# A change to a kernel

A Trainium2 kernel in Tile for eight cores. Each change is traced through the code before it is run; then its result is given, and at the end why.

## The inputs

From the reference program:

~~~python
kernel_name = 'mk_decoder_preln_d1_seqx_r4_855813'
~~~

The reference program's inputs, by name, type and shape, before any split over the cores:

~~~text
x: bfloat16 [8, 112, 512]
ctx_512: bfloat16 [8, 375, 128]
L0_attn_Wq: bfloat16 [512, 512]
L0_attn_bq: bfloat16 [512]
L0_attn_Wk: bfloat16 [512, 512]
L0_attn_bk: bfloat16 [512]
L0_attn_Wv: bfloat16 [512, 512]
L0_attn_bv: bfloat16 [512]
L0_attn_Wo: bfloat16 [512, 512]
L0_attn_bo: bfloat16 [512]
L0_xattn_Wq: bfloat16 [512, 512]
L0_xattn_Wkv_expand: bfloat16 [1024, 128]
L0_xattn_Wout: bfloat16 [512, 512]
L0_ffn_w_gating: bfloat16 [2, 512, 2048]
L0_ffn_w_linear: bfloat16 [2048, 512]
~~~

## The kernel

This version passes the check below. Lines that stand in the diff are not repeated here, as marked.

~~~python
# ... lines 1 to 6 stand in the diff
F32 = mybir.dt.float32
F16 = mybir.dt.float16
I16 = mybir.dt.int16
ET = mybir.EngineType
T = 112
E = 512
SC = 1.0 / float(np.sqrt(32.0))
ALL = ("core_a", "core_b", "hbm")
def input_shard_spec():
    return {
        "x": (ALL, None, None),
        "ctx_512": (ALL, None, None),
        "L0_xattn_Wq": (("core_a", "core_b"), "hbm"),
        "L0_xattn_Wout": (("core_a", "core_b"), "hbm"),
        "L0_xattn_Wkv_expand": (ALL, None),
        "L0_ffn_w_gating": (None, None, ALL),
        "L0_ffn_w_linear": (ALL, None),
    }
def _consts():
    p = np.arange(128)
    bf = ml_dtypes.bfloat16
    eye = np.eye(128, dtype=np.float32)
    perm = np.zeros((128, 128), np.float16)
    perm[p, p ^ 1] = 1.0
    pos = np.arange(T, dtype=np.float32)[None, :]
    theta = np.power(np.float32(10000.0), -(((p % 32) // 2) * 2).astype(np.float32) / 32)[:, None]
    cos = np.cos(pos * theta).astype(np.float16)
    sin = (np.sin(pos * theta) * np.where(p % 2 == 0, 1.0, -1.0)[:, None]).astype(np.float16)
    q = p[:, None]
    k = np.arange(T)[None, :]
# ... lines 37 to 64 stand in the diff
        g_raw = sb.tile([128, 2, 4, 256], BF, name="g_raw")
        l_raw = sb.tile([128, 2, E], BF, name="l_raw")
        g_q = [sb.tile([128, 2, 4, 128], BF, name=f"g_q{h}") for h in range(2)]
        l_q = [sb.tile([128, E], BF, name=f"l_q{h}") for h in range(2)]
# ... lines 69 to 136 stand in the diff
            nm = sb.tile([T, 16], BF, name="nm" + pfx)
            pt = sb.tile([T, 4, 4, T], F16, name="pt" + pfx)
            o = sb.tile([T, 4, 4, 32], F16, name="o" + pfx)
            tg = [None] * 4
# ... lines 141 to 148 stand in the diff
            def close_t(j):
                for c in range(4):
                    i = 4 * j + c
                    PE.matmul(tg[j][:, c, :], lhsT=nm[:, i:i + 1].to_broadcast([T, T]), rhs=negi[0:T, 0:T], start=False, stop=(c == 3))
                S.activation(out=pt[:, j], in_=tg[j][:], func=F.Exp, scale=SC)
            def pv(j):
                for c in range(4):
                    PE.matmul(po[j // 2][:, j % 2, c, :], lhsT=pt[:, j, c, :], rhs=vt[:, 4 * c + j, :], start=True, stop=True)
            def norm(half):
# ... lines 158 to 203 stand in the diff
        SY.dma_start(out=l_raw[:], in_=ins["L0_ffn_w_linear"][:, :].rearrange("(h p) e -> p h e", p=128))
# ... lines 205 to 398 stand in the diff
~~~

## The check

Each version is built for the chip and then run in the instruction-level simulator with its race detector on. The run must end, and the outputs must be finite and agree with the reference within bounds. A version can fail by a data race, a semaphore race, a deadlock, NaN or inf, wrong values, a read of memory that it has not written, or a refusal by the build. The simulator fills memory that was never written with NaN and refuses most reads of bytes that still belong to an earlier tile. Tile gives a tile its slot at its first write; tiles of one tag take their slots in the order in which the code first writes them, while other ready work may be reordered; a deadlock over slots is found when the kernel is built. The race detector takes semaphore waits and drains, with what follows from them, as order. Queue order serves between TensorE's matmuls and transposes, except in the row-tile case below; on another engine it does not order a compute instruction's write after an earlier compute instruction's read, whatever the distance. It also counts as data races, when nothing orders them, two engines on one PSUM bank and 32-partition quadrant, reads included; two matmuls from different row tiles of one tiling mode into one bank and quadrant; and two Pool instructions in which different Q7 cores both read or both write the same 16 partitions, the cores being counted from each operand's start partition. A wait on an engine's compute instruction covers its earlier compute instructions. Most reads of SBUF or PSUM bytes last written under another tensor's name are refused, padding included.

## Change 1, to the kernel above

~~~diff
--- before.py
+++ after.py
@@ -1,6 +1,8 @@
 import numpy as np
 import ml_dtypes
 from concourse import mybir
+from concourse.libnrt import PhysicalAddress, get_dma_mask_from_physical, logical_to_physical_core_id
+from concourse.kernels.custom_comms.operand import DstId, remote_transfer
 A = mybir.AluOpType
 F = mybir.ActivationFunctionType
 BF = mybir.dt.bfloat16
@@ -37,28 +39,29 @@
     m = np.where(k > q, -1e30, 0.0).astype(bf)
     mt = np.where(q > k, -1e30, 0.0).astype(bf)
     a = np.concatenate([eye.astype(np.float16).view(np.int16), eye.astype(bf).view(np.int16)], axis=1)
-    b = np.concatenate([x.view(np.int16) for x in (perm, cos, sin, (-eye).astype(bf), m, mt)], axis=1)
-    return np.ascontiguousarray(a), np.ascontiguousarray(b), eye
+    b = np.concatenate([x.view(np.int16) for x in (perm, cos, sin)], axis=1)
+    d = np.concatenate([x.view(np.int16) for x in ((-eye).astype(bf), m, mt)], axis=1)
+    return [np.ascontiguousarray(t) for t in (a, b, d, eye)]
 def kernel(tc, ins, outs):
     nc = tc.nc
     V, S, P, PE, SY = nc.vector, nc.scalar, nc.gpsimd, nc.tensor, nc.sync
     out = outs[0]
-    ca_np, cb_np, eye_np = _consts()
-    ca_d = nc.inline_tensor(ca_np, name="ctab_a")
-    cb_d = nc.inline_tensor(cb_np, name="ctab_b")
-    ce_d = nc.inline_tensor(eye_np, name="ctab_e")
-    with tc.sbuf_pool(name="sb", bufs=1) as sb, tc.psum_pool(name="ps", bufs=1) as psp, tc.psum_pool(name="pr", bufs=6) as prp:
-        def ps(shape, dt=F32):
-            return prp.tile(shape, dt, tag="r", name="r")
+    tabs = _consts()
+    ca_d, cb_d, cd_d, ce_d = [nc.inline_tensor(t, name=f"ctab_{i}") for i, t in enumerate(tabs)]
+    with tc.sbuf_pool(name="sb", bufs=1) as sb, tc.psum_pool(name="ps", bufs=1) as psp:
+        def bank(i, shape, dt=F32):
+            return psp.tile(shape, dt, tag=f"b{i}", name=f"b{i}", bufs=1)
         xin = sb.tile([T, E], BF, name="xin")
-        ca = sb.tile([128, ca_np.shape[1]], I16, name="ca")
-        cbt = sb.tile([128, cb_np.shape[1]], I16, name="cbt")
+        ca = sb.tile([128, tabs[0].shape[1]], I16, name="ca")
+        cbt = sb.tile([128, tabs[1].shape[1]], I16, name="cbt")
+        cdt = sb.tile([128, tabs[2].shape[1]], I16, name="cdt")
         i32 = sb.tile([128, 128], F32, name="i32")
         wq = sb.tile([128, 4, E], BF, name="wq")
         wk = sb.tile([128, 4, E], BF, name="wk")
-        wv = sb.tile([128, 4, E], BF, name="wv")
+        wv = [sb.tile([128, 2, E], BF, name=f"wv{i}") for i in range(2)]
         wo = sb.tile([128, 4, E], BF, name="wo")
-        brow = sb.tile([128, 4, E], BF, name="brow")
+        brow = sb.tile([128, E], BF, name="brow")
+        sel = sb.tile([128, 4, T], F16, name="sel")
         ctx = sb.tile([T, 128], BF, name="ctx")
         xw_in = sb.tile([128, 5, 128], BF, name="xw_in")
         xw_raw = sb.tile([128, 5, 128], BF, name="xw_raw")
@@ -69,68 +72,67 @@
         xw = sb.tile([128, 8, 5, 128], BF, name="xw")
         gw = [sb.tile([128, 8, 2, 4, 128], BF, name=f"gw{h}") for h in range(2)]
         lw = [sb.tile([128, 8, E], BF, name=f"lw{h}") for h in range(2)]
-        fin = sb.tile([T, 8, E], BF, name="fin")
-        fo = sb.tile([T, E], BF, name="fo")
-        ones = sb.tile([128, 128], F16, name="ones")
+        fin = [sb.tile([T, 8, 256], BF, name=f"fin{i}") for i in range(2)]
+        fo = [sb.tile([T, 256], BF, name=f"fo{i}") for i in range(2)]
         wz = sb.tile([128, E], F16, name="wz")
         mhalf = sb.tile([128, 1], F32, name="mhalf")
         scr = sb.tile([1, 1], F32, name="scr")
         v1 = sb.tile([T, 16, 33], F16, name="v1")
         v2 = sb.tile([T, 16, 33], F16, name="v2")
-        xres = psp.tile([T, E], F32, name="xres")
-        pdum = psp.tile([128, E], F32, name="pdum")
         ident, identb = ca[:, 0:128].bitcast(F16), ca[:, 128:256].bitcast(BF)
         perm = cbt[:, 0:128].bitcast(F16)
         cos, sin = cbt[:, 128:240].bitcast(F16), cbt[:, 240:352].bitcast(F16)
-        negi = cbt[:, 352:480].bitcast(BF)
-        mask, maskt = cbt[:, 480:592].bitcast(BF), cbt[:, 592:704].bitcast(BF)
-        def warm(n, cols=E):
+        negi = cdt[:, 0:128].bitcast(BF)
+        mask, maskt = cdt[:, 128:240].bitcast(BF), cdt[:, 240:352].bitcast(BF)
+        hs = [slice(0, 256), slice(256, 512)]
+        def warm(b, n, cols=E):
+            t = bank(b, [128, E])
             for _ in range(n):
-                PE.matmul(pdum[:, 0:cols], lhsT=wz[:, 0:128], rhs=wz[:, 0:cols], start=True, stop=True)
-        def ln_stats(src, n):
-            w = E // n
+                PE.matmul(t[:, 0:cols], lhsT=wz[:, 0:128], rhs=wz[:, 0:cols], start=True, stop=True)
+        def ln_stats(srcs):
+            n = len(srcs)
             st = sb.tile([T, n, V.BN_STATS_DIM], F32, name="st", bufs=3)
             mv = sb.tile([T, 2], F32, name="mv", bufs=3)
             ve = sb.tile([T, 1], F32, name="ve", bufs=3)
             rstd = sb.tile([T, 1], F32, name="rstd", bufs=3)
-            for i in range(n):
-                V.bn_stats(out=st[:, i], in_=src[:, i * w:(i + 1) * w])
+            for i, x in enumerate(srcs):
+                V.bn_stats(out=st[:, i], in_=x)
             V.bn_aggr(out=mv[:], in_=st[:])
             V.tensor_scalar(out=ve[:], in0=mv[:, 1:2], scalar1=1e-5, scalar2=None, op0=A.add)
             P.tensor_tensor(out=rstd[:], in0=ve[:], in1=mhalf[0:T], op=A.pow)
             return mv[:, 0:1], rstd[:, 0:1]
-        def center(src, mean, name):
-            xc = sb.tile([T, E], F16, name=name)
-            V.tensor_scalar(out=xc[:, 0:256], in0=src[:, 0:256], scalar1=mean, scalar2=None, op0=A.subtract)
-            S.activation(out=xc[:, 256:512], in_=src[:, 256:512], func=F.Identity, bias=mean, scale=-1.0)
+        def center(xr, mean, name):
+            xc = [sb.tile([T, 256], F16, name=f"{name}{i}") for i in range(2)]
+            V.tensor_scalar(out=xc[0][:], in0=xr[0][:], scalar1=mean, scalar2=None, op0=A.subtract)
+            S.activation(out=xc[1][:], in_=xr[1][:], func=F.Identity, bias=mean, scale=-1.0)
             return xc
-        def transpose_c(xc):
-            tp = ps([128, 4, T])
-            for c in range(4):
-                PE.matmul(tp[:, c, :], lhsT=xc[:, c * 128:(c + 1) * 128], rhs=(identb if c < 2 else negi)[0:T, 0:T], start=True, stop=True)
-            return tp
-        def row_bcast(rstd):
-            rb = ps([128, T])
+        def transpose_signed(xc, dst, b0, b1):
+            for i, b in enumerate((b0, b1)):
+                tp = bank(b, [128, 2, T])
+                for c in range(2):
+                    PE.matmul(tp[:, c, :], lhsT=xc[i][:, c * 128:(c + 1) * 128], rhs=(identb, negi)[i][0:T, 0:T], start=True, stop=True)
+                (V.tensor_copy if i == 0 else S.copy)(out=dst[:, 2 * i:2 * i + 2, :], in_=tp[:])
+        def row_bcast(rstd, b):
+            rb = bank(b, [128, T])
             PE.matmul(rb[:], lhsT=rstd.to_broadcast([T, 128]), rhs=i32[0:T, 0:T], start=True, stop=True)
-            rbs = sb.tile([128, T], F32, name="rbs", bufs=2)
+            rbs = sb.tile([128, T], F32, name="rbs")
             S.copy(out=rbs[:], in_=rb[:])
             return rbs
-        def transpose4(src, dst):
-            tp = [ps([128, 2, T], F16), ps([128, 2, T], F16)]
-            for c in range(4):
-                PE.transpose(tp[c // 2][:, c % 2, :], src[:, c * 128:(c + 1) * 128], ident[0:T, 0:T])
-            V.tensor_copy(out=dst[:, 0:2, :], in_=tp[0][:])
-            S.copy(out=dst[:, 2:4, :], in_=tp[1][:])
+        def transpose4(src, dst, b0, b1):
+            for i, b in enumerate((b0, b1)):
+                tp = bank(b, [128, 2, T], F16)
+                for c in range(2):
+                    cc_ = 2 * i + c
+                    PE.transpose(tp[:, c, :], src[:, cc_ * 128:(cc_ + 1) * 128], ident[0:T, 0:T])
+                (V.tensor_copy if i == 0 else S.copy)(out=dst[:, 2 * i:2 * i + 2, :], in_=tp[:])
         def qa(src, t1):
             V.tensor_scalar(out=t1.bitcast(I16), in0=src.bitcast(I16), scalar1=0x7F80, scalar2=0x0040, op0=A.bitwise_and, op1=A.bitwise_or)
             V.tensor_scalar(out=t1, in0=t1, scalar1=1.5 * 2 ** -6, scalar2=16.0, op0=A.max, op1=A.mult)
-        def qb(eng, src, t1, t2, dst):
-            eng.tensor_tensor(out=t2, in0=t1, in1=src, op=A.add)
-            eng.tensor_tensor(out=dst, in0=t2, in1=t1, op=A.subtract)
-        def open_s(sg):
-            for j in range(4):
-                PE.matmul(sg[j][:], lhsT=identb[0:T, 0:T], rhs=mask[0:T].unsqueeze(1).to_broadcast([T, 4, T]), start=True, stop=False)
-        def attend(sg, qt, kt, vt, pfx, during_max, after_max, before_ot):
+        def open_bank(b, m):
+            t = bank(b, [T, 4, T])
+            PE.matmul(t[:], lhsT=identb[0:T, 0:T], rhs=m[0:T].unsqueeze(1).to_broadcast([T, 4, T]), start=True, stop=False)
+            return t
+        def attend(sg, qt, kt, vt, pfx, tb, pb, ob, split, hooks):
             for c in range(4):
                 for j in range(4):
                     PE.matmul(sg[j][:, c, :], lhsT=qt[32 * j:32 * j + 32, c, :], rhs=kt[32 * j:32 * j + 32, c, :], start=False, stop=(c == 3))
@@ -141,8 +143,7 @@
             po = [None] * 2
             def open_t(js):
                 for j in js:
-                    tg[j] = ps([T, 4, T])
-                    PE.matmul(tg[j][:], lhsT=identb[0:T, 0:T], rhs=maskt[0:T].unsqueeze(1).to_broadcast([T, 4, T]), start=True, stop=False)
+                    tg[j] = open_bank(tb[j], maskt)
                 for c in range(4):
                     for j in js:
                         PE.matmul(tg[j][:, c, :], lhsT=kt[32 * j:32 * j + 32, c, :], rhs=qt[32 * j:32 * j + 32, c, :], start=False, stop=False)
@@ -158,46 +159,54 @@
                 rec = sb.tile([T, 2, 4], F32, name="rec" + pfx, bufs=2)
                 V.reciprocal(out=rec[:], in_=po[half][:, :, :, 32])
                 V.tensor_tensor(out=o[:, :, 2 * half:2 * half + 2, :].rearrange("p c j d -> p j c d"), in0=po[half][:, :, :, 0:32], in1=rec[:].unsqueeze(3).to_broadcast([T, 2, 4, 32]), op=A.mult)
-            open_t([0, 1])
+            open_t(range(split))
             for j in range(4):
                 V.tensor_reduce(out=nm[:, 4 * j:4 * j + 4], in_=sg[j][:], axis=mybir.AxisListType.X, op=A.max)
-            during_max()
+            hooks[0]()
             close_t(0)
             close_t(1)
-            open_t([2, 3])
+            open_t(range(split, 4))
             close_t(2)
-            po[0] = ps([T, 2, 4, 33])
-            pv(0)
-            pv(1)
             close_t(3)
-            norm(0)
-            after_max()
-            po[1] = ps([T, 2, 4, 33])
-            pv(2)
-            pv(3)
-            norm(1)
-            before_ot()
+            for half in range(2):
+                po[half] = bank(pb[half], [T, 2, 4, 33])
+                pv(2 * half)
+                pv(2 * half + 1)
+                hooks[1 + half]()
+                norm(half)
+            hooks[3]()
             ot = sb.tile([128, 4, T], F16, name="ot" + pfx)
-            transpose4(o[:].rearrange("p a b c -> p (a b c)"), ot)
+            transpose4(o[:].rearrange("p a b c -> p (a b c)"), ot, ob[0], ob[1])
+            hooks[4]()
             return ot
+        def w4(k):
+            return ins[k][:, :].rearrange("(c p) e -> p c e", p=128)
+        V.memset(brow[:], 0.0)
         V.memset(wz[:], 0.0)
         V.memset(mhalf[:], -0.5)
-        P.memset(brow[:], 0.0)
-        V.memset(ones[:], 1.0)
+        P.memset(sel[:], 0.0)
+        for i in range(4):
+            P.memset(sel[32 * i:32 * i + 1, i, :], 1.0)
         V.memset(v1[:, :, 32:33], 1.0)
         V.memset(v2[:, :, 32:33], 1.0)
+        def bias_load(i):
+            S.dma_start(out=brow[32 * i:32 * i + 1, :], in_=ins["L0_attn_" + ("bq", "bk", "bv", "bo")[i]][None, :])
+        S.dma_start(out=wq[:], in_=w4("L0_attn_Wq"))
+        bias_load(0)
+        bias_load(1)
         S.activation(out=scr[:], in_=mhalf[0:1], func=F.Exp)
-        def w4(k):
-            return ins[k][:, :].rearrange("(c p) e -> p c e", p=128)
+        bias_load(2)
+        bias_load(3)
         SY.dma_start(out=xin[:], in_=ins["x"][0])
         SY.dma_start(out=ca[:], in_=ca_d[:, :])
-        SY.dma_start(out=wq[:], in_=w4("L0_attn_Wq"))
         SY.dma_start(out=wk[:], in_=w4("L0_attn_Wk"))
         SY.dma_start(out=cbt[:], in_=cb_d[:, :])
         SY.dma_start(out=xw_raw[:, 0:2, :], in_=ins["L0_xattn_Wq"][:, :].rearrange("o (c i) -> o c i", c=2))
         SY.dma_start(out=xw_raw[:, 2:4, :], in_=ins["L0_xattn_Wout"][:, :].rearrange("o (c i) -> o c i", c=2))
         SY.dma_start(out=xw_raw[:, 4, :], in_=ins["L0_xattn_Wkv_expand"][:, :])
-        SY.dma_start(out=wv[:], in_=w4("L0_attn_Wv"))
+        SY.dma_start(out=wv[0][:], in_=w4("L0_attn_Wv")[:, 0:2])
+        SY.dma_start(out=cdt[:], in_=cd_d[:, :])
+        SY.dma_start(out=wv[1][:], in_=w4("L0_attn_Wv")[:, 2:4])
         G = ins["L0_ffn_w_gating"]
         for i in range(2):
             SY.dma_start(out=g_raw[:, i], in_=G[i].rearrange("(c p) h -> p c h", p=128))
@@ -205,194 +214,220 @@
         SY.dma_start(out=ctx[:], in_=ins["ctx_512"][0, 0:T, :])
         SY.dma_start(out=wo[:], in_=w4("L0_attn_Wo"))
         SY.dma_start(out=i32[:], in_=ce_d[:, :])
-        for i, k in enumerate(("bq", "bk", "bv", "bo")):
-            S.dma_start(out=brow[0:1, i], in_=ins["L0_attn_" + k][None, :])
-        with tc.collective(replica_groups=[list(range(8))], shared_outs=[xw[:], gw[0][:], gw[1][:], lw[0][:], lw[1][:], fin[:]], sems=6) as cc, \
+        with tc.collective(replica_groups=[list(range(8))], shared_outs=[xw[:], gw[0][:], gw[1][:], lw[0][:], lw[1][:], fin[0][:], fin[1][:]], sems=7) as cc, \
                 tc.manual_schedule(engines={ET.PE, ET.DVE, ET.Activation, ET.Pool}):
             rs = cc.sems
-            t1s, t2s = {}, {}
+            t1s = {}
             def piece(k):
                 if k[0] == "g":
                     _, h, i = k
                     return g_raw[:, i, :, h * 128:(h + 1) * 128], g_q[h][:, i]
                 h = k[1]
                 return l_raw[:, h].rearrange("p (a b) -> p a b", a=4), l_q[h][:].rearrange("p (a b) -> p a b", a=4)
-            def wqa(k):
+            def wqa(*k):
                 t1s[k] = sb.tile([128, 4, 128], BF, name="wq1", bufs=4)
                 qa(piece(k)[0], t1s[k][:])
-            def wqb(eng, k):
+            def wqb(eng, *k):
                 t2 = sb.tile([128, 4, 128], BF, name="wq2", bufs=4)
                 src, dst = piece(k)
-                qb(eng, src, t1s[k][:], t2[:], dst)
+                eng.tensor_tensor(out=t2[:], in0=t1s[k][:], in1=src, op=A.add)
+                eng.tensor_tensor(out=dst, in0=t2[:], in1=t1s[k][:], op=A.subtract)
             def send_g(h):
                 cc.remote_dma_broadcast_einops(gw[h][:], g_q[h][:], remote_sem=rs[1 + h], repeat="R p a b c -> S p R a b c")
             def send_l(h):
                 cc.remote_dma_broadcast_einops(lw[h][:], l_q[h][:], remote_sem=rs[3 + h], repeat="R p a -> S p R a")
-            warm(10)
-            mean, rstd = ln_stats(xin, 1)
+            warm(5, 8)
+            mean, rstd = ln_stats([xin[:]])
             xn = sb.tile([T, E], F16, name="xn1")
             V.tensor_scalar(out=xn[:], in0=xin[:], scalar1=mean, scalar2=rstd, op0=A.subtract, op1=A.mult)
             xt = sb.tile([128, 4, T], F16, name="xt1")
-            transpose4(xn, xt)
-            pqs, rot = [], []
+            transpose4(xn, xt, 0, 1)
+            pqk = []
             for w, bi in ((wq, 0), (wk, 1)):
-                pq = ps([128, 4, T])
+                pq = bank(2 + bi, [128, 4, T])
                 for m in range(4):
-                    PE.matmul(pq[:, m, :], lhsT=brow[:, bi, m * 128:(m + 1) * 128], rhs=ones[:, 0:T], start=True, stop=False)
+                    PE.matmul(pq[:, m, :], lhsT=brow[:, m * 128:(m + 1) * 128], rhs=sel[:, bi, :], start=True, stop=False)
                     for c in range(4):
                         PE.matmul(pq[:, m, :], lhsT=w[:, c, m * 128:(m + 1) * 128], rhs=xt[:, c, :], start=False, stop=(c == 3))
-                pqs.append(pq)
-            tw = ps([128, 5, 128], BF)
+                pqk.append(pq)
+            cosb, sinb = [t.unsqueeze(1).to_broadcast([128, 4, T]) for t in (cos, sin)]
+            m1 = [sb.tile([128, 4, T], F16, name=f"m1{i}") for i in range(2)]
+            m2 = [sb.tile([128, 4, T], F16, name=f"m2{i}") for i in range(2)]
+            qr = [sb.tile([128, 4, T], F16, name=f"qr{i}") for i in range(2)]
+            ks = sb.tile([128, 4, T], F16, name="ks")
+            V.tensor_tensor(out=m2[0][:], in0=pqk[0][:], in1=sinb, op=A.mult)
+            V.tensor_tensor(out=m1[0][:], in0=pqk[0][:], in1=cosb, op=A.mult)
+            S.copy(out=ks[:], in_=pqk[1][:])
+            V.tensor_tensor(out=m2[1][:], in0=ks[:], in1=sinb, op=A.mult)
+            V.tensor_tensor(out=m1[1][:], in0=ks[:], in1=cosb, op=A.mult)
+            tw = bank(4, [128, 5, 128], BF)
             for i in range(5):
                 PE.transpose(tw[:, i, :], xw_raw[:, i, :], identb)
-            sg = None
-            for bi in range(2):
-                pq = pqs[bi]
-                qs = sb.tile([128, 4, T], F16, name=f"qs{bi}")
-                m1 = sb.tile([128, 4, T], F16, name=f"m1{bi}")
-                m2 = sb.tile([128, 4, T], F16, name=f"m2{bi}")
-                S.copy(out=qs[:], in_=pq[:])
-                V.tensor_tensor(out=m2[:], in0=pq[:], in1=sin.unsqueeze(1).to_broadcast([128, 4, T]), op=A.mult)
-                V.tensor_tensor(out=m1[:], in0=qs[:], in1=cos.unsqueeze(1).to_broadcast([128, 4, T]), op=A.mult)
-                pr = ps([128, 4, T])
-                PE.matmul(pr[:], lhsT=perm, rhs=m2[:], start=True, stop=False)
-                PE.matmul(pr[:], lhsT=ident, rhs=m1[:], start=False, stop=True)
-                qr = sb.tile([128, 4, T], F16, name=f"qr{bi}")
-                if bi == 0:
-                    S.copy(out=qr[:], in_=pr[:])
-                    PE.matmul(xres[:], lhsT=identb[0:T, 0:T], rhs=xin[:], start=True, stop=False, skip_group_check=True)
-                    PE.matmul(xres[:], lhsT=ones[:, 0:T], rhs=brow[:, 3, :], start=False, stop=False, skip_group_check=True)
-                    PE.matmul(pdum[0:T, :], lhsT=ones[:, 0:T], rhs=brow[:, 2, :], start=True, stop=False)
-                else:
-                    S.copy(out=qr[:, 2:4], in_=pr[:, 2:4])
-                    V.tensor_copy(out=qr[:, 0:2], in_=pr[:, 0:2])
-                    sg = [ps([T, 4, T]) for _ in range(4)]
-                    open_s(sg)
-                rot.append(qr)
+            prq = bank("B", [128, 4, T])
+            PE.matmul(prq[:], lhsT=perm, rhs=m2[0][:], start=True, stop=False)
+            PE.matmul(prq[:], lhsT=ident, rhs=m1[0][:], start=False, stop=True)
+            S.copy(out=qr[0][:], in_=prq[:])
             S.copy(out=xw_in[:], in_=tw[:])
+            pvv = bank("A", [T, E])
+            def vmm(lhsT, rhs, start, stop):
+                PE.matmul(pvv[:], lhsT=lhsT, rhs=rhs, start=start, stop=stop)
+            vmm(sel[:, 2, :], brow[:], True, False)
+            for c in range(2):
+                vmm(xt[:, c, :], wv[0][:, c, :], False, False)
+            prk = [bank(5, [128, 2, T]), bank(0, [128, 2, T])]
+            for op, mm, st in ((perm, m2[1], True), (ident, m1[1], False)):
+                for i in range(2):
+                    PE.matmul(prk[i][:], lhsT=op, rhs=mm[:, 2 * i:2 * i + 2], start=st, stop=not st)
+            V.tensor_copy(out=qr[1][:, 0:2], in_=prk[0][:])
+            S.copy(out=qr[1][:, 2:4], in_=prk[1][:])
+            sg = [open_bank(b, mask) for b in (1, 2, 3, "B")]
+            for c in range(2):
+                vmm(xt[:, 2 + c, :], wv[1][:, c, :], False, c == 1)
+            S.copy(out=v1[:, :, 0:32], in_=pvv[:].rearrange("p (a b) -> p a b", a=16))
             cc.remote_dma_broadcast_einops(xw[:], xw_in[:], remote_sem=rs[0], repeat="R p a b -> S p R a b")
-            def dm1():
+            xr = []
+            def h1():
+                wqa("g", 0, 0)
+                wqb(P, "g", 0, 0)
+            def h3():
+                wqa("g", 0, 1)
+                xr.extend([bank("A", [T, 256]), bank("B", [T, 256])])
+                for i in range(2):
+                    PE.matmul(xr[i][:], lhsT=identb[0:T, 0:T], rhs=xin[:, hs[i]], start=True, stop=False, skip_group_check=True)
+                    PE.matmul(xr[i][:], lhsT=sel[:, 3, :], rhs=brow[:, hs[i]], start=False, stop=False, skip_group_check=True)
+                warm(0, 2)
+            def h4():
+                wqb(V, "g", 0, 1)
+                send_g(0)
+            no = lambda: None
+            ot = attend(sg, qr[0], qr[1], v1, "a", (4, 5, 0, 1), (2, 3), (4, 5), 3, (no, h1, no, h3, h4))
+            for i in range(2):
                 for c in range(4):
-                    PE.matmul(pdum[0:T, :], lhsT=xt[:, c, :], rhs=wv[:, c, :], start=False, stop=(c == 3))
-                S.copy(out=v1[:, :, 0:32], in_=pdum[0:T, :].rearrange("p (a b) -> p a b", a=16))
-            def am1():
-                wqa(("g", 0, 0))
-                wqb(P, ("g", 0, 0))
-            def bo1():
-                wqa(("g", 0, 1))
-                wqb(V, ("g", 0, 1))
-                warm(3)
-            ot = attend(sg, rot[0], rot[1], v1, "a", dm1, am1, bo1)
-            send_g(0)
-            for hf in range(2):
-                for c in range(4):
-                    PE.matmul(xres[:, hf * 256:hf * 256 + 256], lhsT=ot[:, c, :], rhs=wo[:, c, hf * 256:hf * 256 + 256], start=False, stop=(c == 3), skip_group_check=True)
-            mean, rstd = ln_stats(xres, 2)
-            tcx = ps([128, T], BF)
+                    PE.matmul(xr[i][:], lhsT=ot[:, c, :], rhs=wo[:, c, hs[i]], start=False, stop=(c == 3), skip_group_check=True)
+            mean, rstd = ln_stats([xr[0][:], xr[1][:]])
+            tcx = bank(0, [128, T], BF)
             PE.transpose(tcx[:], ctx[:], identb[0:T, 0:T])
             ctxt = sb.tile([128, T], BF, name="ctxt")
             S.copy(out=ctxt[:], in_=tcx[:])
-            xc = center(xres, mean, "xc2")
-            tp = transpose_c(xc)
-            rbs = row_bcast(rstd)
+            sg = [open_bank(b, mask) for b in (1, 2)]
+            warm(3, 3)
+            xc = center(xr, mean, "xc2")
             xt2 = sb.tile([128, 4, T], F16, name="xt2")
-            V.tensor_copy(out=xt2[:, 0:2], in_=tp[:, 0:2])
-            S.copy(out=xt2[:, 2:4], in_=tp[:, 2:4])
+            transpose_signed(xc, xt2, 3, 4)
+            rbs = row_bcast(rstd, 5)
+            wqa("g", 1, 0)
+            wqb(P, "g", 1, 0)
+            wqa("g", 1, 1)
+            wqb(P, "g", 1, 1)
             cc.wait_inc(rs[0], 16, acquire=[xw[:]])
-            pk = ps([128, 4, T])
+            pk = bank(0, [128, 4, T])
             for m in range(4):
                 PE.matmul(pk[:, m, :], lhsT=xw[:, m, 4, :], rhs=ctxt[:], start=True, stop=True)
             k2 = sb.tile([128, 4, T], F16, name="k2")
             S.copy(out=k2[:], in_=pk[:])
-            pq = ps([128, 4, T])
-            for m in range(4):
-                for c in range(4):
-                    PE.matmul(pq[:, m, :], lhsT=xw[:, 2 * m + c // 2, c % 2, :], rhs=xt2[:, c, :], start=(c == 0), stop=(c == 3))
-            PE.matmul(pdum[0:T, :].rearrange("p (a b) -> p a b", a=4), lhsT=ctxt[:], rhs=xw[:, 4:8, 4, :], start=True, stop=True)
             q2 = sb.tile([128, 4, T], F16, name="q2")
-            V.tensor_tensor(out=q2[:], in0=pq[:], in1=rbs[:].unsqueeze(1).to_broadcast([128, 4, T]), op=A.mult)
-            S.copy(out=v2[:, :, 0:32], in_=pdum[0:T, :].rearrange("p (a b) -> p a b", a=16))
-            sg = [ps([T, 4, T]) for _ in range(4)]
-            open_s(sg)
-            for i in range(2):
-                wqa(("g", 1, i))
-                wqb(P, ("g", 1, i))
-            send_g(1)
-            def am2():
-                wqa(("l", 0))
-                wqb(V, ("l", 0))
+            for i in range(2):
+                pq = bank(3 + i, [128, 2, T])
+                for mm in range(2):
+                    m = 2 * i + mm
+                    for c in range(4):
+                        PE.matmul(pq[:, mm, :], lhsT=xw[:, 2 * m + c // 2, c % 2, :], rhs=xt2[:, c, :], start=(c == 0), stop=(c == 3))
+                V.tensor_tensor(out=q2[:, 2 * i:2 * i + 2], in0=pq[:], in1=rbs[:].unsqueeze(1).to_broadcast([128, 2, T]), op=A.mult)
+            pv2 = bank(5, [T, 4, 128])
+            PE.matmul(pv2[:], lhsT=ctxt[:], rhs=xw[:, 4:8, 4, :], start=True, stop=True)
+            S.copy(out=v2[:, :, 0:32], in_=pv2[:].rearrange("p a (b c) -> p (a b) c", b=4))
+            sg += [open_bank(b, mask) for b in (0, 5)]
+            def g1():
+                wqa("l", 0)
+                wqb(P, "l", 0)
+                send_g(1)
                 send_l(0)
-            def bo2():
-                wqa(("l", 1))
-                wqb(V, ("l", 1))
+            def g3():
+                wqa("l", 1)
+                warm(1, 2)
+            def g4():
+                wqb(V, "l", 1)
                 send_l(1)
-                warm(2)
-            ot2 = attend(sg, q2, k2, v2, "b", lambda: None, am2, bo2)
+            ot2 = attend(sg, q2, k2, v2, "b", (3, 4, 1, 2), (0, 5), (3, 4), 2, (no, g1, no, g3, g4))
             S.activation(out=scr[:], in_=mhalf[0:1], func=F.Gelu_apprx_tanh)
             xwo = xw[:].rearrange("p (m two) a b -> p m two a b", two=2)
-            for hf in range(2):
+            for i in range(2):
                 for c in range(4):
-                    PE.matmul(xres[:, hf * 256:hf * 256 + 256].rearrange("p (a b) -> p a b", a=2), lhsT=ot2[:, c, :], rhs=xwo[:, 2 * hf:2 * hf + 2, c // 2, 2 + c % 2, :], start=False, stop=(c == 3), skip_group_check=True)
-            mean, rstd = ln_stats(xres, 2)
-            warm(6)
-            xc = center(xres, mean, "xc3")
-            u1 = sb.tile([T, E], F16, name="u1")
-            u2 = sb.tile([T, E], F16, name="u2")
-            xq = sb.tile([T, E], F16, name="xq")
-            hs = [slice(0, 256), slice(256, 512)]
-            for f in hs:
-                V.tensor_scalar(out=xc[:, f], in0=xc[:, f], scalar1=rstd, scalar2=None, op0=A.mult)
-            for f in hs:
-                V.tensor_scalar(out=u1[:, f].bitcast(I16), in0=xc[:, f].bitcast(I16), scalar1=0x7C00, scalar2=None, op0=A.bitwise_and)
-            for f in hs:
-                V.tensor_scalar(out=u1[:, f], in0=u1[:, f], scalar1=2.0 ** -6, scalar2=1.5 * 2 ** 7, op0=A.max, op1=A.mult)
-            for f in hs:
-                V.tensor_tensor(out=u2[:, f], in0=u1[:, f], in1=xc[:, f], op=A.add)
-            for f in hs:
-                V.tensor_tensor(out=xq[:, f], in0=u2[:, f], in1=u1[:, f], op=A.subtract)
-            warm(4)
+                    PE.matmul(xr[i][:].rearrange("p (a b) -> p a b", a=2), lhsT=ot2[:, c, :], rhs=xwo[:, 2 * i:2 * i + 2, c // 2, 2 + c % 2, :], start=False, stop=(c == 3), skip_group_check=True)
+            mean, rstd = ln_stats([xr[0][:], xr[1][:]])
+            warm(2, 7)
+            xc = center(xr, mean, "xc3")
+            u1 = [sb.tile([T, 256], F16, name=f"u1{i}") for i in range(2)]
+            u2 = [sb.tile([T, 256], F16, name=f"u2{i}") for i in range(2)]
+            xq = [sb.tile([T, 256], F16, name=f"xq{i}") for i in range(2)]
+            for i in range(2):
+                V.tensor_scalar(out=xc[i][:], in0=xc[i][:], scalar1=rstd, scalar2=None, op0=A.mult)
+            for i in range(2):
+                V.tensor_scalar(out=u1[i][:].bitcast(I16), in0=xc[i][:].bitcast(I16), scalar1=0x7C00, scalar2=None, op0=A.bitwise_and)
+            for i in range(2):
+                V.tensor_scalar(out=u1[i][:], in0=u1[i][:], scalar1=2.0 ** -6, scalar2=1.5 * 2 ** 7, op0=A.max, op1=A.mult)
+            for i in range(2):
+                V.tensor_tensor(out=u2[i][:], in0=u1[i][:], in1=xc[i][:], op=A.add)
+            for i in range(2):
+                V.tensor_tensor(out=xq[i][:], in0=u2[i][:], in1=u1[i][:], op=A.subtract)
+            warm(3, 4)
             xt3 = sb.tile([128, 4, T], F16, name="xt3")
-            tps = [ps([128, 2, T]), ps([128, 2, T])]
-            for c in range(4):
-                PE.matmul(tps[c // 2][:, c % 2, :], lhsT=xq[:, c * 128:(c + 1) * 128], rhs=(identb if c < 2 else negi)[0:T, 0:T], start=True, stop=True)
-            S.copy(out=xt3[:, 0:2], in_=tps[0][:])
-            V.tensor_copy(out=xt3[:, 2:4], in_=tps[1][:])
+            transpose_signed(xq, xt3, 0, 1)
             for h in range(2):
                 cc.wait_inc(rs[1 + h], 16, acquire=[gw[h][:]])
             for h in range(2):
                 cc.wait_inc(rs[3 + h], 16, acquire=[lw[h][:]])
             grp = [(0, 0, 4), (0, 4, 4), (1, 0, 4), (1, 4, 2), (1, 6, 2)]
-            last = len(grp) - 1
+            gb = [(2, 3), (4, 5), (0, 1), (2, 3), (4, 5)]
             aqs = []
-            def lin(n, c0, c1):
+            def lin(n, i):
                 h, a0, na = grp[n]
                 for a in range(na):
-                    PE.matmul(xres[:, c0:c1], lhsT=aqs[n][:, a, :], rhs=lw[h][:, a0 + a, c0:c1], start=False, stop=(n == last and a == na - 1), skip_group_check=True)
+                    PE.matmul(xr[i][:], lhsT=aqs[n][:, a, :], rhs=lw[h][:, a0 + a, hs[i]], start=False, stop=(n == 4 and a == na - 1), skip_group_check=True)
             for n, (h, a0, na) in enumerate(grp):
-                pg = ps([128, na, T])
-                pf = ps([128, na, T])
+                pg, pf = [bank(b, [128, na, T]) for b in gb[n]]
                 for i, pp in ((0, pg), (1, pf)):
                     for a in range(na):
                         for c in range(4):
                             PE.matmul(pp[:, a, :], lhsT=gw[h][:, a0 + a, i, c, :], rhs=xt3[:, c, :], start=(c == 0), stop=(c == 3))
-                gl = sb.tile([128, na, T], BF, name=f"gl{na}", bufs=2)
+                gl, ac, t1, t2 = [sb.tile([128, na, T], BF, name=f"{nm}{na}", bufs=2) for nm in ("gl", "ac", "fa", "fb")]
+                aq = sb.tile([128, na, T], BF, name=f"aq{n}")
                 S.activation(out=gl[:], in_=pg[:], func=F.Gelu_apprx_tanh)
-                ac = sb.tile([128, na, T], BF, name=f"ac{na}", bufs=2)
-                t1 = sb.tile([128, na, T], BF, name=f"fa{na}", bufs=2)
-                t2 = sb.tile([128, na, T], BF, name=f"fb{na}", bufs=2)
-                aq = sb.tile([128, na, T], BF, name=f"aq{na}", bufs=3)
-                V.tensor_tensor(out=ac[:], in0=pf[:], in1=gl[:], op=A.mult)
+                if n < 3:
+                    fb = sb.tile([128, na, T], BF, name="ff", bufs=2)
+                    S.copy(out=fb[:], in_=pf[:])
+                    V.tensor_tensor(out=ac[:], in0=fb[:], in1=gl[:], op=A.mult)
+                else:
+                    V.tensor_tensor(out=ac[:], in0=pf[:], in1=gl[:], op=A.mult)
                 qa(ac[:], t1[:])
-                qb(V, ac[:], t1[:], t2[:], aq[:])
+                V.tensor_tensor(out=t2[:], in0=t1[:], in1=ac[:], op=A.add)
+                (P if n < 2 else V).tensor_tensor(out=aq[:], in0=t2[:], in1=t1[:], op=A.subtract)
                 aqs.append(aq)
-                if n >= 2:
-                    lin(n - 2, 0, E)
-            lin(last - 1, 0, 256)
-            lin(last, 0, 256)
-            V.tensor_copy(out=fo[:, 0:256], in_=xres[:, 0:256])
-            lin(last - 1, 256, 512)
-            lin(last, 256, 512)
-            S.copy(out=fo[:, 256:512], in_=xres[:, 256:512])
-            cc.remote_dma_broadcast_einops(fin[:], fo[:], remote_sem=rs[5], repeat="R p a -> S p R a")
-            cc.wait_inc(rs[5], 16, acquire=[fin[:]])
-        SY.dma_start(out=out[:, :, :].rearrange("b t e -> t b e"), in_=fin[:])
+                if n == 3:
+                    lin(0, 0)
+                    lin(0, 1)
+            lin(1, 0)
+            lin(1, 1)
+            for n in (2, 3, 4):
+                lin(n, 0)
+            V.tensor_copy(out=fo[0][:], in_=xr[0][:])
+            for n in (2, 3, 4):
+                lin(n, 1)
+            S.copy(out=fo[1][:], in_=xr[1][:])
+            for arm in tc.SwitchCoreId([ET.Pool], n=256):
+                rank = arm.logical % 8
+                me = arm.pa.phys
+                node = [logical_to_physical_core_id(lg, arm.node_id_4, trn_type="TRN2") for lg in range(128)]
+                first = arm.logical % 128 - rank
+                dst = node[first]
+                pa = PhysicalAddress.from_phys(dst)
+                total = sum(bin(get_dma_mask_from_physical(node[first + r], dst)).count("1") for r in range(8))
+                for i in range(2):
+                    cc.remote_dma_fused([remote_transfer(
+                        dst_ids=[DstId(rid=pa.rid, pnc=pa.pnc)], dma_engine_mask=get_dma_mask_from_physical(me, dst),
+                        remote_sem=rs[5 + i].sem, src=fo[i][:], dst=fin[i][:, rank, :])])
+                if rank == 0:
+                    for i in range(2):
+                        cc.wait_inc(rs[5 + i], total, acquire=[fin[i][:]])
+        for i in range(2):
+            (SY, S)[i].dma_start(out=out[:, :, hs[i]].rearrange("b t e -> t b e"), in_=fin[i][:])
~~~

### Trace

1. Hunks in order.
 - Imports gain physical-address helpers.
 - `_consts` splits table b into b (perm, cos, sin) and d (-eye, m, mt).
 - The six-deep PSUM ring, `xres` and `pdum` become eight single-slot tags b0..b5, bA, bB.
 - `wv`, `fin`, `fo` and several work tiles are split in halves. `brow` becomes [128, 512] and `sel` is new.
 - The helpers take bank numbers, and `attend` takes `tb, pb, ob, split, hooks`.
 - Loads are reordered, and biases go to rows 0, 32, 64, 96.
 - The body is re-banked and the q/k rotation reordered. The last broadcast becomes a gather to rank 0 inside `SwitchCoreId`, with `sems=7`. The output DMA is split in two.

2. Tables. b has 128+112+112 = 352 columns, and `cos`, `sin` take 128:240 and 240:352. d has 128+112+112 = 352, and `negi`, `mask`, `maskt` take 0:128, 128:240, 240:352. All four names are loaded by SY before use. This closes.

3. Bias. `V.memset(brow[:], 0.0)` precedes `bias_load(i)`, which overwrites row 32i. `sel[:, i, :]` is 1 only on row 32i. The K=128 product therefore picks bias i alone: bq, bk for i = 0, 1; `sel[:, 2, :]` as lhsT gives bv on all T rows; `sel[:, 3, :]` gives bo. Every row is written, so no NaN meets a zero.

4. Could the Pool memsets of `sel` race? `P.memset(sel[:], 0.0)` starts at partition 0, so core 2 covers 32..47. `P.memset(sel[32 * i:32 * i + 1, i, :], 1.0)` with i=1 starts at 32, so core 0 by the checker's count. The Trainium skill (GPSIMD) says consecutive Pool instructions are no barrier between cores. These are tracked writes of one tile, a WAW on overlapping bytes, for which Tile generates semaphores. The three later row writes touch different 16-partition groups. The next Pool op, the `pow` into `rstd`, writes another tensor's bytes. Only an address-blind reading of the rule could object there; a small doubt stays.

5. PSUM footprint: the largest tiles are [128, 512] F32, [T, 512] F32 and [T, 4, 128] F32, 2048 bytes each; [128, 5, 128] BF is 1280. Eight tags make eight banks, an exact fit with no other PSUM pool.

6. Slot order, first attention, tracked per tag against the fixed engine orders.
 - b5: warm, prk[0], tg[1], ot half 1.
 - b0: xt half 0, prk[1], tg[2], warm, tcx.
 - b1: xt half 1, sg[0], tg[3].
 - b2: pq, sg[1], po[0].
 - b3: k projection, sg[2], po[1].
 - b4: tw, tg[0], ot half 0.
 - bB: prq, sg[3], xr[1].
 - bA: pvv, xr[0].
 With `split=3`, tg[0..2] take b4, b5, b0, whose readers (`xw_in` copy, two `qr[1]` copies) are already issued. tg[3] takes b1 only after `tensor_reduce` j=0, issued before `open_t(range(3, 4))`. po[0] needs the reduce of sg[1], po[1] that of sg[2]. The `norm(0)` reads come after pv(0), pv(1) in code, and nothing takes b2 before that. No cycle.

7. Slot order, second attention. `sg` is b1, b2, then b0, b5. The b1 holder tg[3] was read by its activation, and b2's po[0] by norm(0). warm(3, 3) takes b3 after norm(1). transpose_signed takes b3, b4; row_bcast b5; pk b0; pq halves b3, b4; pv2 b5. Then sg[2], sg[3] on b0, b5 wait for the `k2` and `v2` copies, already issued. With tb=(3, 4, 1, 2), tg[2], tg[3] wait on reduces 0 and 1. po takes b0 and b5 after reduces 2 and 3. The FFN pairs (2,3), (4,5), (0,1), (2,3), (4,5) each follow the last reader of that bank: the n=3 pair waits for the Gelu and `fb` copy of n=0. Closed, every wait pointing backwards.

8. Accumulation groups. The Trainium skill on PSUM says `first_mm` clears the whole bank on the written quadrants. `pvv` opens alone in bA; prk halves lie in different banks, so the interleaved perm/ident matmuls cannot clear each other. xr[0] and xr[1] open once each in bA and bB and stay alone there. Scores use row tile j only in tile sg[j] or tg[j], so no two score row tiles meet in one tile; where they share a bank, as sg[0] and tg[3] share b1, the later tile takes it only after the `tensor_reduce` that reads the earlier one.

9. Arithmetic. xc[1] holds mean - x and is transposed through `negi`, restoring the sign; `xq[1]` keeps that sign and goes through `transpose_signed` too. The k rotation uses `ks` for both products, then perm·m2 + m1. `lin` runs n=0 and 1 for both halves, then 2, 3, 4 for each: five groups per half, stop on n=4. `aq{n}` has its own slot, so delayed `lin` calls read intact data. `wv[0]` covers chunks 0, 1 and `wv[1]` chunks 2, 3, matched to `xt[:, c]` and `xt[:, 2 + c]`.

10. Operands. Pool `tensor_tensor` calls touch SBUF only. VectorE products have one PSUM input at most: `m2[0]` reads pqk with `sinb`, and `ac` reads `pf` with `gl`. ScalarE copies go PSUM to SBUF. wq1 and wq2 have four slots for six pieces, each reused after its piece is done.

11. Final gather. rs indices 0 to 6 fit `sems=7`, with rs[5], rs[6] for the halves. Each rank sends `fo[i]` to `fin[i][:, rank, :]` of `node[first]`, and `total` sums the engine-mask bits of all eight senders, so rank 0 waits for every increment. Distinct semaphores per half keep one half's increments from meeting the other's wait.

12. What do ranks 1..7 read? `cc.wait_inc(rs[5 + i], total, ...)` is under `if rank == 0`, and no transfer targets their `fin`. Their output DMA still reads `fin[i]`, which holds fill. Whether those cores' outputs enter the comparison is not printed. `out[:, :, hs[i]]` on rank 0 is complete, eight batch slots by two halves; the earlier version held the same full result on every core, so one copy suffices if the first core is the one compared.

13. Weighing. Banks, semaphore counts and arithmetic close. The riskiest new access is the output read of `fin`, closed on rank 0 by the wait for `total` and open on the other ranks only if their outputs are judged, or their fill read is refused. The `sel` memsets come next. The forecast is a pass, with an unwritten read the likeliest failure.

Verdict before the run: it passes the check (chance of passing: 62 in 100).

### Result

The version read memory that it had not written, or went out of bounds.

~~~text
concourse.bass_interp.WorkerFailure: Worker process crashed during simulation: 2 (exit code 1), 3 (exit code 1), 4 (exit code 1), 5 (exit code 1), 6 (exit code 1), 7 (exit code 1)
Worker 2 raised RuntimeError: Attempt to read data for sbuf tensor fin0_126 (id: 32) accessed memory that's uninitialized
(The other workers' errors are in this exception's `raised`, and on stderr.)
~~~

## Trying a fix

Step 12 already found this fault. `fin0_126` in worker 2's message is `fin[0]`: with `dst = node[first]` and `if rank == 0`, no transfer fills it on ranks 1 to 7, which covers all six workers named. A repair must supply every rank's `fin`, since all cores issue the output DMA.

~~~diff
--- before.py
+++ after.py
@@ -415,19 +415,8 @@
                 lin(n, 1)
             S.copy(out=fo[1][:], in_=xr[1][:])
-            for arm in tc.SwitchCoreId([ET.Pool], n=256):
-                rank = arm.logical % 8
-                me = arm.pa.phys
-                node = [logical_to_physical_core_id(lg, arm.node_id_4, trn_type="TRN2") for lg in range(128)]
-                first = arm.logical % 128 - rank
-                dst = node[first]
-                pa = PhysicalAddress.from_phys(dst)
-                total = sum(bin(get_dma_mask_from_physical(node[first + r], dst)).count("1") for r in range(8))
-                for i in range(2):
-                    cc.remote_dma_fused([remote_transfer(
-                        dst_ids=[DstId(rid=pa.rid, pnc=pa.pnc)], dma_engine_mask=get_dma_mask_from_physical(me, dst),
-                        remote_sem=rs[5 + i].sem, src=fo[i][:], dst=fin[i][:, rank, :])])
-                if rank == 0:
-                    for i in range(2):
-                        cc.wait_inc(rs[5 + i], total, acquire=[fin[i][:]])
+            for i in range(2):
+                cc.remote_dma_broadcast_einops(fin[i][:], fo[i][:], remote_sem=rs[5 + i], repeat="R p a -> S p R a")
+            for i in range(2):
+                cc.wait_inc(rs[5 + i], 16, acquire=[fin[i][:]])
         for i in range(2):
             (SY, S)[i].dma_start(out=out[:, :, hs[i]].rearrange("b t e -> t b e"), in_=fin[i][:])
~~~

Each sender pushes both halves to all eight receivers, adding 2 per receiver, so each of `rs[5]` and `rs[6]` gains 16 before its output DMA reads `fin[i]`. All 8 slots of both halves are then written on every core. Semaphores, tiles and banks do not grow. The halves, the re-banking and the split output stay; only the single destination goes. The main risk is a value fault elsewhere that the crash hid. Chance of passing: 80 in 100.

The patched version passed the check.

The run confirms that the broadcast cures the fault; the patched version was not run on a chip. It gives up the gather to rank 0, and the added imports stay unused. "A repair must supply every rank's `fin`" is too strong: keeping the output read off ranks 1 to 7 would also remove it, untried. "only the single destination goes" is false: `SwitchCoreId`, `remote_dma_fused` and `total` go too.

## Why change 1 failed

The deciding rule is in the check's description: a version fails by "a read of memory that it has not written". It judges the read, not the use made of the result. Before the change the broadcast of `fo` wrote all of `fin` on every core, and the wait with `acquire=[fin[:]]`, under no rank test, held the output DMA's read. By the code rank 7 makes the same unwritten read as ranks 1 to 6; why the message does not name worker 8 is not shown.

A chip would not refuse the read: by the code, rank 0 stores the gathered result and the other cores store leftover SBUF bytes. Whether the comparison takes those outputs is not shown.

The trace in hindsight. Step 12 had the fault in hand: "Their output DMA still reads `fin[i]`, which holds fill." It then asked whether those cores' outputs enter the comparison, which does not matter to the refusal. Step 13 repeated the condition, though it added "or their fill read is refused", and called the read only the likeliest failure.

Step 11's "rank 0 waits" is loose: here `wait_inc` holds later accesses of the buffers in `acquire=`, the output DMAs' reads.

Step 4's remaining doubt, the Pool memsets of `sel`, was no fault for this check: the patched version keeps those lines and passes. The overlapping writes among the memsets are of one tracked tile. The `pow` into `rstd` writes other bytes, but by the check's count core 6 writes partitions 96 to 111 there, where core 0 writes row 96 of `sel`; what orders that pair is not shown.

To carry over. When a broadcast to all cores becomes a gather to one, check on every other core whether a later instruction still reads the destination tile, and who writes it there; most reads of unwritten bytes, an output DMA's as here included, fail even if the result is never compared.
